# A change to a kernel

A Trainium2 kernel in raw Bass. Each change is traced through the code before it is run; then its result is given, and at the end why.

## The inputs

The reference program's inputs, by name, type and shape:

~~~text
x: float32 [1, 256, 256]
ctx_1024: float32 [1, 4096, 256]
mask_BxS2_bf1: bool [1, 4096]
L0_xattn_ln_x_g: float32 [256]
L0_xattn_ln_x_b: float32 [256]
L0_xattn_ln_l_g: float32 [256]
L0_xattn_ln_l_b: float32 [256]
L0_xattn_qn_g: float32 [64]
L0_xattn_kn_g: float32 [64]
L0_xattn_Wq: float32 [256, 1024]
L0_xattn_Wkv: float32 [256, 2048]
L0_xattn_Wout: float32 [1024, 256]
L0_xattn_bout: float32 [256]
L0_attn_Wq: float32 [256, 256]
L0_attn_bq: float32 [256]
L0_attn_Wk: float32 [256, 256]
L0_attn_bk: float32 [256]
L0_attn_Wv: float32 [256, 256]
L0_attn_bv: float32 [256]
L0_attn_Wo: float32 [256, 256]
L0_attn_bo: float32 [256]
L0_attn_Wfc: float32 [256, 256]
L0_attn_bfc: float32 [256]
L0_attn_proj: float32 [44, 16]
L0_ffn_Wg: float32 [256, 8]
L0_ffn_W1: float32 [8, 256, 1024]
L0_ffn_b1: float32 [8, 1024]
L0_ffn_W2: float32 [8, 1024, 256]
L0_ffn_b2: float32 [8, 256]
L0_ffn_Ws1: float32 [256, 1024]
L0_ffn_bs1: float32 [1024]
L0_ffn_Ws2: float32 [1024, 256]
L0_ffn_bs2: float32 [256]
~~~

## The kernel

This version passes the check below. Parts that the changes do not touch are left out, as marked.

~~~python
from contextlib import ExitStack
import concourse.bass as bass
from concourse import mybir
ALU = mybir.AluOpType
ACT = mybir.ActivationFunctionType
AX_X = mybir.AxisListType.X
F32 = mybir.dt.float32
F32R = mybir.dt.float32r
U32 = mybir.dt.uint32
P = 128
D = 256
KD = D // P
NQ = 256
QT = NQ // P
# ... lines 15 to 17 left out
H = 16
# ... lines 19 to 28 left out
DHP = 16
# ... lines 30 to 32 left out
VW = DHP + 1
# ... lines 34 to 94 left out
def perceiver_kernel(nc, a, out):
    with ExitStack() as outer:
        def sem(name):
            return outer.enter_context(nc.semaphore(name))
# ... lines 99 to 101 left out
        ident = keep("ident", [P, P])
# ... lines 103 to 108 left out
        attention(nc, sem, block, a, x_res, ident, ones, neg_half, fw, ew, attended)
        with ExitStack() as scope:
            ew.rest(lambda name, shape, dt=F32: scope.enter_context(nc.sbuf_tensor(name, shape, dt)))
            performer(nc, sem, block, a, x_res, ident, ones, neg_half, fw, ew, attended, performed)
            experts(nc, sem, block, a, x_res, out, ident, neg_half, fw, ew, performed)
# ... lines 114 to 116 left out
        last = nc.tensor.matmul(out, stationary(k, s), moving(k, m), start=n == 0, stop=n == len(terms) - 1)
# ... lines 118 to 121 left out
def attention(nc, sem, block, a, x_res, ident, ones, neg_half, fw, ew, attended):
    FIRST = 2 * NU + 2
    with ExitStack() as ctx:
# ... lines 125 to 142 left out
        q_parts = ring(2, "q_parts", [P, 2, 2, NQ], F32R)
# ... lines 144 to 151 left out
        probs = ring(4, "probs", [P, 2, 2, NQ])
        probs_sum = ring(2, "probs_sum", [P, 2, 2, NQ])
        heads_out, inverse = [affine[b][:].rearrange("p k i n -> p k (i n)") for b in range(2)]
# ... lines 155 to 158 left out
        s_ps = [[ctx.enter_context(nc.psum_tensor(f"s_ps{h}{c}", [P, 2, NQ], F32)) for c in range(2)] for h in range(2)]
        o_ps = [ctx.enter_context(nc.psum_tensor(f"o_ps{b}", [P, 2, NQ], F32)) for b in range(2)]
# ... lines 161 to 179 left out
        kept_done, totals_done, inverse_done, out_kept, y_done, y_added = (
            sem("kept_done"), sem("totals_done"), sem("inverse_done"), sem("out_kept"), sem("y_done"), sem("y_added"))
# ... lines 182 to 260 left out
        def _(sp):
# ... lines 262 to 304 left out
            for h in range(H // KD):
                sp.dma_start(fw.proj_bd[DHP * h:DHP * (h + 1), h, :], a["L0_attn_proj"]).then_inc(fw.proj_in, 16)
# ... lines 307 to 316 left out
        def _(pe):
# ... lines 318 to 332 left out
            def transpose_z(u):
# ... lines 334 to 339 left out
                for k in range(KD):
                    for i in range(2):
                        last = nc.tensor.transpose(zt_ps(u, k)[:, i * P:(i + 1) * P], z[u % 2][:, i, k * P:(k + 1) * P], ident[:])
# ... lines 343 to 354 left out
            def transpose_q(t):
                pe.wait_ge(qn_done, t + 1)
                for i in range(2):
                    for j in range(QT):
                        last = nc.tensor.transpose(q_ps(t, i)[:, j * P:(j + 1) * P], qn[:, j, i, :], ident[:])
                last.then_inc(qt_done, 1)
            def transpose_k(n):
# ... lines 362 to 369 left out
                for j in range(2):
                    last = nc.tensor.transpose(kt_ps(n)[:, j * P:(j + 1) * P], kn_at(n)[:, j].rearrange("p c d -> p (c d)"), ident[:])
# ... lines 372 to 442 left out
            keep_busy(nc, s_ps[1][1][:, 0, 0:P], ident[:], ident[:], 14)
            transpose_z(0)
            keep_busy(nc, s_ps[1][1][:, 0, 0:P], ident[:], ident[:], 12)
# ... lines 446 to 511 left out
            keep_busy(nc, kv_ps[0][:, 0, :], ident[:], fw.w["Wq"][:, 0, :], 2)
        @block.scalar
        def _(act):
# ... lines 515 to 529 left out
            def gain(u):
# ... lines 531 to 543 left out
                nc.scalar.activation(xn[:, 2 * u:2 * u + 2, :, 0, :].rearrange("p i k n -> p k i n"), affine[u % 2][:], ACT.Copy).then_inc(xn_hi, 1)
            def queries_hi(t):
# ... lines 546 to 548 left out
                nc.scalar.activation(wq[:, :, 0, :], wq_raw[:], ACT.Copy).then_inc(wq_hi, 1)
# ... lines 550 to 553 left out
            def keep_qt(t):
                act.wait_ge(qt_done, t + 1)
                nc.scalar.activation(q_parts[t % 2][:, :, 0, :], o_ps[t % 2][:], ACT.Copy, scale=gqk_col[:]).then_inc(qt_hi, 1)
# ... lines 557 to 562 left out
            def keep_raw(n):
                if kn_prior[n] is not None:
                    act.wait_ge(kt_done, kn_prior[n] + 1)
                nc.scalar.activation(kn_at(n).rearrange("p j c d -> p (j c d)"), kv_ps[n % 2][:, 0, :], ACT.Copy).then_inc(raw_done, 1)
            def keep_v(n):
# ... lines 568 to 571 left out
                nc.scalar.activation(v_at(n).rearrange("p j c d -> p (j c d)"), kv_ps[n % 2][:, 1, :],
                                     ACT.Copy, scale=tile_mask[:, t:t + 1]).then_inc(v_kept, 1)
            def keep_kt(n):
# ... lines 575 to 581 left out
                nc.scalar.activation(kt_at(n)[:, 0, :], kt_ps(n), ACT.Copy).then_inc(kt_hi, 1)
# ... lines 583 to 589 left out
            def keep_sums(g):
# ... lines 591 to 593 left out
                if g < NPASS - 1:
                    nc.scalar.activation(heads_out, o_ps[g % 2][:], ACT.Copy).then_inc(kept_done, 1)
                else:
                    for j in range(2):
                        nc.scalar.activation(heads_out[:, j, :], o_ps[g % 2][:, j, :], ACT.Copy).then_inc(kept_done, 1)
            def weights_hi(g):
                act.wait_ge(w_in, 32 * (g + 1))
                nc.scalar.activation(w_quad[g % 2][:, :, 0, :], w_raw[:], ACT.Copy).then_inc(w_hi, 1)
# ... lines 602 to 697 left out
        def _(dve):
# ... lines 699 to 723 left out
            def offset(u):
# ... lines 725 to 728 left out
                nc.vector.scalar_tensor_tensor(mean_off[b][:], mean_var[b][:, 0, 0:1], -1.0, rstd[b][:, 0:1], ALU.mult, ALU.mult).then_inc(off_done, 1)
            def center(u):
# ... lines 731 to 733 left out
                nc.vector.tensor_scalar(z[b][:, 1, :], source(u)[:, 1, :], mean_var[b][:, 1, 0:1], rstd[b][:, 1:2],
                                        ALU.subtract, ALU.mult).then_inc(z_second, 1)
# ... lines 736 to 749 left out
            def scale_q(t):
                dve.wait_ge(q_rms_done, t + 1)
                nc.vector.scalar_tensor_tensor(qn[:].rearrange("p j i (c d) -> p (j i c) d", d=DH),
                                               q_rms[:].unsqueeze(2).to_broadcast([P, 2 * 4, DH]), 1.0 / RMS_FLOOR,
                                               o_ps[t % 2][:].rearrange("p j (h d) -> p (j h) d", d=DH), ALU.min, ALU.mult).then_inc(qn_done, 1)
            def qt_rest(t):
                dve.wait_ge(qt_hi, t + 1)
                nc.vector.scalar_tensor_tensor(q_parts[t % 2][:, :, 1, :], o_ps[t % 2][:], gqk_col[:], q_parts[t % 2][:, :, 0, :].bitcast(F32),
                                               ALU.mult, ALU.subtract).then_inc(qt_lo, 1)
            def scale_k(n):
# ... lines 760 to 768 left out
                nc.vector.scalar_tensor_tensor(kn_at(n), k_rms[n % 2][:].unsqueeze(3).to_broadcast([P, 2, 2, DH]), 1.0 / RMS_FLOOR,
                                               k_rows, ALU.min, ALU.mult).then_inc(kn_done, 1)
            def add_weights(n, c):
# ... lines 772 to 776 left out
                if t == 0:
                    if g >= 2:
                        dve.wait_ge(totals_done, g - 1)
                    nc.vector.tensor_scalar(total, probs_at(n)[:, :, c, :], seen, None, ALU.mult).then_inc(sum_done, 1)
                else:
                    nc.vector.scalar_tensor_tensor(total, probs_at(n)[:, :, c, :], seen, total, ALU.mult, ALU.add).then_inc(sum_done, 1)
# ... lines 783 to 790 left out
            def normalise(g, part):
# ... lines 792 to 795 left out
                nc.vector.reciprocal(inverse[:, j, half], totals_ps(g)[:, j, half]).then_inc(inverse_done, 1)
                dve.wait_ge(inverse_done, 4 * g + part + 1)
                nc.vector.tensor_tensor(heads_out[:, j, half], heads_out[:, j, half], inverse[:, j, half], ALU.mult).then_inc(out_kept, 1)
# ... lines 799 to 803 left out
            def add_heads():
                added = NPASS - 1
                dve.wait_ge(y_added, added)
                for j in range(2):
                    dve.wait_ge(totals_done, NPASS + j)
                    nc.vector.reciprocal(inverse_q[:, j], totals_q(j)).then_inc(inverse_done, 1)
                    dve.wait_ge(inverse_done, 4 * (NPASS - 1) + j + 1)
                    for c in range(2):
                        for i in range(QT):
# ... lines 813 to 815 left out
                            nc.vector.scalar_tensor_tensor(x_res[:, i, :], head_ps(j, c, i), inverse_q[:, j, i, c:c + 1], x_res[:, i, :],
                                                           ALU.mult, ALU.add).then_inc(y_added, 1)
# ... lines 818 to 835 left out
            nc.vector.scalar_tensor_tensor(gqk_col[:], gq_col[:, 0:1], DH ** -0.5, gq_col[:, 1:2], ALU.mult, ALU.mult).then_inc(col_done, 1)
            link(nc.vector.scalar_tensor_tensor(gqk[:], gq[:, 0, :], DH ** -0.5, gq[:, 1, :], ALU.mult, ALU.mult))
# ... lines 838 to 844 left out
            link(nc.vector.scalar_tensor_tensor(bound[:, 0:DH], gqk[:], -1.0, gqk[:], ALU.mult, ALU.max))
# ... lines 846 to 850 left out
            link(nc.vector.tensor_scalar(bound[:, DH + 1:DH + 2], bound[:, DH:DH + 1], float(DH), -EXP_ROOM, ALU.mult, ALU.add))
            nc.vector.tensor_scalar(minus_bound[:], bound[:, DH + 1:DH + 2], 0.0, -1.0, ALU.max, ALU.mult).then_inc(bound_done, 1)
# ... lines 853 to 912 left out
            for e in range(FIRST, STEPS - 4, 4):
# ... lines 914 to 936 left out
                if e == FIRST:
                    dve.wait_ge(bout_in, 16)
                    nc.vector.tensor_tensor(x_res[:], x_res[:], bout[:].unsqueeze(1).to_broadcast([P, QT, D]), ALU.add).then_inc(bout_added, 1)
# ... lines 940 to 964 left out
        def _(pool):
# ... lines 966 to 971 left out
            def root_of(u):
                pool.wait_ge(aggr_done, u + 1)
                if u == 0:
                    nc.gpsimd.tensor_scalar(var_eps[u % 2][:], mean_var[u % 2][:, :, 1], 1.0 + LN_EPS, LN_EPS ** 2, ALU.mult, ALU.add).then_inc(eps_done, 1)
# ... lines 976 to 985 left out
            nc.gpsimd.memset(neg_half[:], -0.5).then_inc(const_done, 1)
            nc.gpsimd.memset(ident[:], 0.0).then_inc(ident_zeroed, 1)
            pool.wait_ge(ident_zeroed, 1)
            nc.gpsimd.affine_select(out=ident[:], in_=ident[:], compare_op=ALU.not_equal, fill=1.0,
                                    base=0, pattern=[[-1, P]], channel_multiplier=1).then_inc(ident_done, 1)
            pool.wait_ge(const_done, 1)
            root_of(0)
            root_of(1)
            nc.gpsimd.memset(ones[:], 1.0).then_inc(const_done, 1)
            root_q(0)
            root_of(2)
            root(0)
            root(1)
            root(2)
            root_of(3)
            root(3)
            root_of(4)
            nc.gpsimd.memset(fw.proj_bd[:], 0.0).then_inc(fw.blocks_zeroed, 1)
            nc.gpsimd.memset(fw.diag_bd[:], 0.5 * DHP ** -0.5).then_inc(fw.blocks_started, 1)
            nc.gpsimd.memset(fw.pair_mask[:], 1.0).then_inc(fw.blocks_started, 1)
            for m in range(FIRST // 2):
                e = 2 * m
                if m:
                    root(e + 2)
                    root(e + 3)
                if m and m + 2 in unit_of:
                    root_of(unit_of[m + 2])
                if m == query_pair(1, 0):
                    root_q(1)
                if m == 10:
                    pool.wait_ge(fw.blocks_started, 2)
                    for k, (tile, pattern, rows_of) in enumerate(((fw.diag_bd, [[-DHP, H // KD]], DHP), (fw.pair_mask, [[-M, 2], [0, VW]], M))):
                        nc.gpsimd.affine_select(out=tile[:], in_=tile[:], compare_op=ALU.is_ge, fill=0.0, base=0,
                                                pattern=pattern, channel_multiplier=1).then_inc(fw.blocks_half, 1)
                        pool.wait_ge(fw.blocks_half, 1 + k)
                        nc.gpsimd.affine_select(out=tile[:], in_=tile[:], compare_op=ALU.is_ge, fill=0.0, base=rows_of - 1,
                                                pattern=[[-s, c] for s, c in pattern], channel_multiplier=-1).then_inc(fw.blocks_done, 1)
            root(FIRST + 2)
            root(FIRST + 3)
            for e in range(FIRST, STEPS - 4, 4):
                root(e + 4)
                root(e + 5)
                if e in query_at:
                    root_q(query_at[e])
                root(e + 6)
                root(e + 7)
def row_norm(nc, dve, own, eps_done, root_done, src, dst, stats, mean_var, var_eps, rstd):
    for j in range(QT):
        last = nc.vector.bn_stats(stats[:, j, :], src[:, j, :])
    last.then_inc(own, 1)
    dve.wait_ge(own, 1)
    for j in range(QT):
        last = nc.vector.bn_aggr(mean_var[:, j, :], stats[:, j, :])
    last.then_inc(own, 1)
    dve.wait_ge(own, 2)
    nc.vector.tensor_scalar_add(var_eps[:], mean_var[:, :, 1], LN_EPS).then_inc(eps_done, 1)
    dve.wait_ge(root_done, 1)
    for j in range(QT):
        last = nc.vector.tensor_scalar(dst[:, j, :], src[:, j, :], mean_var[:, j, 0:1], rstd[:, j:j + 1],
                                       ALU.subtract, ALU.mult)
    return last
def performer(nc, sem, block, a, x_res, ident, ones, neg_half, fw, ew, attended, performed):
    HH = H // KD
    EW = HH * M
    QUERY, KEY = 0, 1
    with ExitStack() as ctx:
        def sb(name, shape, dt=F32):
            return ctx.enter_context(nc.sbuf_tensor("f_" + name, shape, dt))
        w, columns, spread = fw.w, fw.columns, fw.spread
        stats, mean_var, var_eps, rstd = sb("stats", [P, QT, 6]), sb("mean_var", [P, QT, 2]), sb("var_eps", [P, QT]), sb("rstd", [P, QT])
        z, zt = sb("z", [P, QT, D]), sb("zt", [P, KD, NQ])
        proj_bd, diag_bd, pair_mask = fw.proj_bd, fw.diag_bd, fw.pair_mask
        qk_t = sb("qk_t", [P, 2, KD, 2, NQ], F32R)
        proj_p = sb("proj_p", [P, 2, EW], F32R)
        qk_sq = sb("qk_sq", [P, 2, KD, NQ])
        v_one = sb("v_one", [P, QT, H, VW])
        feat_eps = sb("feat_eps", [P, PAIR])
        top = sb("top", [P, 2, QT * KD, HH])
        top_key = sb("top_key", [P, 2, H])
        less = sb("less", [P, 2, QT * KD, HH])
# ... lines 1066 to 1072 stand in the diff
            sem("f_own"), sem("f_eps_done"), sem("f_root_done"), sem("f_z_done"), sem("f_zt_done"), sem("f_zt_kept"))
        k_done, q_done, v_done = sem("f_k_done"), sem("f_q_done"), sem("f_v_done")
        k_kept, q_kept, k_lo, q_lo, v_kept = sem("f_k_kept"), sem("f_q_kept"), sem("f_k_lo"), sem("f_q_lo"), sem("f_v_kept")
        proj_scaled, proj_hi, proj_split, ones_set = sem("f_proj_scaled"), sem("f_proj_hi"), sem("f_proj_split"), sem("f_ones_set")
        k_exponents, q_exponents = sem("f_k_exponents"), sem("f_q_exponents")
        key_tops, key_top, key_top_all = sem("f_key_tops"), sem("f_key_top"), sem("f_key_top_all")
        k_less, q_less, k_shifted, q_shifted = sem("f_k_less"), sem("f_q_less"), sem("f_k_shifted"), sem("f_q_shifted")
        k_feats, q_feats = sem("f_k_feats"), sem("f_q_feats")
# ... lines 1081 to 1086 stand in the diff
        def v_ps(j):
            return ps[:, 2 * j:2 * j + 2, 360:360 + P]
        def bank(n, j, half):
            return (4 if n == QUERY else 0) + 2 * j + half
        def exponents(n, j):
            b = bank(n, j, 0)
            return ps[:, b:b + 2, 0:EW].rearrange("p b (h m) -> p b h m", m=M)
        def fc_ps(j):
            return ps[:, 7 if j else 0, 0:D]
# ... lines 1096 to 1101 stand in the diff
        def _(sp):
            sp.wait_ge(attended, 1)
            sp.dma_start(ew.w1_raw[1][:], a["ffn_W1"][1].rearrange("(k p) f -> p k f", p=P)).then_inc(ew.w1_in[1], 16)
            sp.dma_start(ew.w2_raw[1][:], a["ffn_W2"][1].rearrange("(t p) n -> p t n", p=P)).then_inc(ew.w2_in[1], 16)
        @block.gpsimd
        def _(pool):
            pool.wait_ge(eps_done, 1)
            nc.gpsimd.tensor_tensor(rstd[:], var_eps[:], neg_half[:, 0:QT], ALU.pow).then_inc(root_done, 1)
            pool.wait_ge(ew.w1_hi, 1)
            pool.wait_ge(zt_kept, 1)
            pool.wait_ge(proj_split, 1)
            nc.gpsimd.tensor_tensor(ew.w1_first[:, :, 1, :], ew.w1_raw[0][:], ew.w1_first[:, :, 0, :].bitcast(F32),
                                    ALU.subtract).then_inc(ew.w1_lo, 1)
            pool.wait_ge(key_top, 1)
            nc.gpsimd.partition_all_reduce(top_key[:, 1, :], top_key[:, 0, :], P, bass.bass_isa.ReduceOp.max).then_inc(key_top_all, 1)
            nc.gpsimd.iota(ew.number[:], [[1, E]], base=0, channel_multiplier=0).then_inc(ew.numbered, 1)
        @block.tensor
        def _(pe):
            def busy(bank, count):
                keep_busy(nc, ps[:, bank, 0:D], ident[:], w["Wq"][:, 0, :], count)
            def transposed(n, name, done):
                for half in range(KD):
                    for k in range(KD):
                        last = nc.tensor.matmul(qt_ps(n, half), w[name][:, k, half * P:(half + 1) * P],
                                                zt[:, k, :], start=k == 0, stop=k == KD - 1)
                    last.then_inc(done, 1)
            def exponents_of(n, parts_done, done):
                for j in range(QT):
                    for half in range(KD):
                        if j == 0:
                            pe.wait_ge(parts_done, half + 1)
                        b = ps[:, bank(n, j, half)]
                        part_products(nc, b[:, 0:EW], lambda k, s: qk_t[:, n, half, s, j * P:(j + 1) * P],
                                      lambda k, s: proj_p[:, s, :], 1)
                        last = nc.tensor.matmul(b[:, EW:EW + HH], qk_sq[:, n, half, j * P:(j + 1) * P],
                                                diag_bd[:], start=True, stop=True)
                    last.then_inc(done, 1)
            pe.wait_ge(fw.w_in, 16 * len(w))
            busy(0, 5)
            pe.wait_ge(z_done, 1)
            for k in range(KD):
                for j in range(QT):
                    last = nc.tensor.transpose(ps[:, k, j * P:(j + 1) * P], z[:, j, k * P:(k + 1) * P], ident[:])
            last.then_inc(zt_done, 1)
            busy(7, 2)
            pe.wait_ge(zt_kept, 1)
            transposed(KEY, "Wk", k_done)
            transposed(QUERY, "Wq", q_done)
            pe.wait_ge(proj_split, 1)
            pe.wait_ge(fw.blocks_done, 2)
            exponents_of(KEY, k_lo, k_exponents)
            pe.wait_ge(q_lo, KD)
            exponents_of(QUERY, q_lo, q_exponents)
            pe.wait_ge(key_top, 1)
            for j in range(QT):
                for half in range(KD):
                    for k in range(KD):
                        last = nc.tensor.matmul(v_ps(j)[:, half, :], zt[:, k, j * P:(j + 1) * P], w["Wv"][:, k, half * P:(half + 1) * P],
                                                start=k == 0, stop=k == KD - 1)
            last.then_inc(v_done, 1)
            pe.wait_ge(q_shifted, 1)
            busy(5, 2)
            for j in range(QT):
                pe.wait_ge(q_shifted, 2)
                pe.wait_ge(q_feats, j + 1)
                for g in range(NPAIR):
                    at = g * NQ + j * P
                    last = nc.tensor.transpose(ps[0:PAIR, 4 + at // 512, at % 512:at % 512 + P],
                                               feats[:, QUERY, j, g * PAIR:(g + 1) * PAIR], ident[:])
            last.then_inc(qp_done, 1)
            pe.wait_ge(k_shifted, 1)
            pe.wait_ge(v_kept, 1)
            for j in range(QT):
                nc.tensor.matmul(ps[0:PAIR, 0, 0:NPAIR * 2 * VW], feat_eps[:], v_one[:, j].rearrange("p h d -> p (h d)"),
                                 start=j == 0, stop=False, skip_group_check=True)
            for j in range(QT):
                pe.wait_ge(k_feats, j + 1)
                for g in range(NPAIR):
                    last = nc.tensor.matmul(ps[0:PAIR, 0, g * 2 * VW:(g + 1) * 2 * VW], feats[:, KEY, j, g * PAIR:(g + 1) * PAIR],
                                            v_one[:, j, 2 * g:2 * g + 2, :].rearrange("p h d -> p (h d)"),
                                            start=False, stop=j == QT - 1, skip_group_check=True)
            last.then_inc(context_done, 1)
            busy(1, 1)
            pe.wait_ge(qp_kept, 1)
            pe.wait_ge(context_kept, 1)
            for half in range(KD):
                for g in range(4 * half, 4 * half + 4):
                    last = nc.tensor.matmul(ps[head_rows(g), 1 + half, 0:NQ], k_ctx[:, g].rearrange("f c d -> f (c d)"),
                                            qp_t[:, g * NQ:(g + 1) * NQ], start=True, stop=True, skip_group_check=True,
                                            tile_position=(0, 32 * (g % 4)))
                last.then_inc(sums_done, 1)
            pe.wait_ge(context_kept, 2)
            for half in range(KD):
                for g in range(4 * half, 4 * half + 4):
                    last = nc.tensor.matmul(ps[head_rows(g), 3 + half, 0:NQ], kv_ctx[:, g].rearrange("f c d -> f (c d)"),
# ... lines 1197 to 1204 stand in the diff
                    last = nc.tensor.matmul(ps[:, 5 + half, 0:NQ], w["Wo"][:, k, half * P:(half + 1) * P], o_t[:, k, :],
# ... lines 1206 to 1213 stand in the diff
                    last = nc.tensor.matmul(fc_ps(j), h_t[:, k, j * P:(j + 1) * P], w["Wfc"][:, k, :],
                                            start=False, stop=k == KD - 1)
                    if k == KD - 1:
                        last.then_inc(fc_done, 1)
        @block.scalar
        def _(act):
            act.wait_ge(attended, 1)
            act.wait_ge(ew.w1_in[0], 16)
            nc.scalar.activation(ew.w1_first[:, :, 0, :], ew.w1_raw[0][:], ACT.Copy).then_inc(ew.w1_hi, 1)
            act.wait_ge(ew.w2_in[0], 16)
            nc.scalar.activation(ew.w2_first[:, :, 0, :], ew.w2_raw[0][:], ACT.Copy).then_inc(ew.w2_hi, 1)
            act.wait_ge(fw.bias_in, 16 * 5)
            def parts(n, name, done, kept):
                for half in range(KD):
                    act.wait_ge(done, half + 1)
                    nc.scalar.activation(qk_t[:, n, half, 0, :], qt_ps(n, half), ACT.Identity, bias=columns[name][:, half:half + 1])
                    nc.scalar.activation(qk_sq[:, n, half, :], qt_ps(n, half), ACT.Square,
                                         bias=columns[name][:, half:half + 1]).then_inc(kept, 1)
            def exponentials(n, shifted, done):
                for j in range(QT):
                    act.wait_ge(shifted, j + 1)
                    nc.scalar.activation(feats[:, n, j], feats[:, n, j], ACT.Exp).then_inc(done, 1)
            parts(KEY, "bk", k_done, k_kept)
            parts(QUERY, "bq", q_done, q_kept)
            exponentials(QUERY, q_shifted, q_feats)
            exponentials(KEY, k_shifted, k_feats)
# ... lines 1240 to 1245 stand in the diff
        @block.vector
        def _(dve):
            flat = proj_bd[:].rearrange("p h m -> p (h m)")
            for j in range(QT):
                last = nc.vector.bn_stats(stats[:, j, :], x_res[:, j, :])
            last.then_inc(own, 1)
            dve.wait_ge(own, 1)
            for j in range(QT):
                last = nc.vector.bn_aggr(mean_var[:, j, :], stats[:, j, :])
            last.then_inc(own, 1)
            dve.wait_ge(own, 2)
            nc.vector.tensor_scalar_add(var_eps[:], mean_var[:, :, 1], LN_EPS).then_inc(eps_done, 1)
            dve.wait_ge(fw.proj_in, 16 * HH)
            nc.vector.tensor_scalar_mul(flat, flat, DHP ** -0.25).then_inc(proj_scaled, 1)
            nc.vector.memset(feat_eps[:], FEAT_EPS).then_inc(ones_set, 1)
            dve.wait_ge(root_done, 1)
            for j in range(QT):
                last = nc.vector.tensor_scalar(z[:, j, :], x_res[:, j, :], mean_var[:, j, 0:1], rstd[:, j:j + 1], ALU.subtract, ALU.mult)
            last.then_inc(z_done, 1)
            dve.wait_ge(proj_scaled, 1)
            nc.vector.tensor_copy(proj_p[:, 0, :], flat).then_inc(proj_hi, 1)
            dve.wait_ge(zt_done, 1)
            nc.vector.tensor_copy(zt[:], ps[:, 0:KD, 0:NQ]).then_inc(zt_kept, 1)
            dve.wait_ge(proj_hi, 1)
            nc.vector.tensor_tensor(proj_p[:, 1, :], flat, proj_p[:, 0, :].bitcast(F32), ALU.subtract).then_inc(proj_split, 1)
            nc.vector.memset(v_one[:], 1.0).then_inc(ones_set, 1)
            dve.wait_ge(fw.bias_in, 16 * 5)
            def lo_parts(n, name, kept, done):
                for half in range(KD):
                    dve.wait_ge(kept, half + 1)
                    nc.vector.scalar_tensor_tensor(qk_t[:, n, half, 1, :], qt_ps(n, half), columns[name][:, half:half + 1],
                                                   qk_t[:, n, half, 0, :].bitcast(F32), ALU.add, ALU.subtract).then_inc(done, 1)
            def shift(n, j, done):
                nc.vector.tensor_tensor(feats[:, n, j].rearrange("p (k h m) -> p k h m", k=KD, m=M), exponents(n, j),
                                        less[:, n, 2 * j:2 * j + 2].unsqueeze(3).to_broadcast([P, KD, HH, M]), ALU.subtract).then_inc(done, 1)
            lo_parts(KEY, "bk", k_kept, k_lo)
            lo_parts(QUERY, "bq", q_kept, q_lo)
            for j in range(QT):
                dve.wait_ge(k_exponents, j + 1)
                nc.vector.reduce_max(top[:, KEY, 2 * j:2 * j + 2], exponents(KEY, j), AX_X).then_inc(key_tops, 1)
            dve.wait_ge(key_tops, 2)
            nc.vector.tensor_tensor(top_key[:, 0, :], top[:, KEY, 0:KD].rearrange("p k h -> p (k h)"),
                                    top[:, KEY, KD:2 * KD].rearrange("p k h -> p (k h)"), ALU.max).then_inc(key_top, 1)
            for j in range(QT):
                dve.wait_ge(q_exponents, j + 1)
                last = nc.vector.reduce_max(top[:, QUERY, 2 * j:2 * j + 2], exponents(QUERY, j), AX_X)
            last.then_inc(own, 1)
            dve.wait_ge(own, 3)
            nc.vector.tensor_tensor(less[:, QUERY], diagonal(QUERY), top[:, QUERY], ALU.add).then_inc(q_less, 1)
            dve.wait_ge(q_less, 1)
            for j in range(QT):
                shift(QUERY, j, q_shifted)
            dve.wait_ge(v_done, 1)
            dve.wait_ge(ones_set, 2)
            for j in range(QT):
                last = nc.vector.tensor_tensor(v_one[:, j, :, 0:DHP].rearrange("p (k h) d -> p k h d", k=KD),
                                               v_ps(j).rearrange("p k (h d) -> p k h d", d=DHP),
                                               spread["bv"][:].rearrange("p (k h d) -> p k h d", k=KD, d=DHP), ALU.add)
            last.then_inc(v_kept, 1)
            dve.wait_ge(key_top_all, 1)
            nc.vector.tensor_tensor(less[:, KEY].rearrange("p (j k) h -> p j (k h)", j=QT).rearrange("p j (k h) -> p j k h", k=KD),
                                    diagonal(KEY).rearrange("p (j k) h -> p j k h", j=QT),
                                    top_key[:, 1, :].rearrange("p (k h) -> p k h", k=KD).unsqueeze(1).to_broadcast([P, QT, KD, HH]),
                                    ALU.add).then_inc(k_less, 1)
            dve.wait_ge(k_less, 1)
            for j in range(QT):
                shift(KEY, j, k_shifted)
            dve.wait_ge(qp_done, 1)
            nc.vector.tensor_scalar_add(qp_t[:], ps[0:PAIR, 4:8].rearrange("p b n -> p (b n)"), FEAT_EPS).then_inc(qp_kept, 1)
            dve.wait_ge(fw.blocks_done, 2)
            dve.wait_ge(context_done, 1)
            sums = ps[0:PAIR, 0, 0:NPAIR * 2 * VW].rearrange("p (g c d) -> p g c d", g=NPAIR, d=VW)
            mask = pair_mask[:, :, 0:DHP].unsqueeze(1).to_broadcast([PAIR, NPAIR, 2, DHP])
# ... lines 1319 to 1329 stand in the diff
                                    ALU.subtract).then_inc(ew.w1_lo, 1)
            for j in range(QT):
                dve.wait_ge(fc_done, j + 1)
                last = nc.vector.scalar_tensor_tensor(x_res[:, j, :], fc_ps(j), 0.0, x_res[:, j, :], ALU.max, ALU.add)
            last.then_inc(performed, 1)
            dve.wait_ge(performed, 1)
def experts(nc, sem, block, a, x_res, out, ident, neg_half, fw, ew, performed):
    E1 = E + 1
    BANKS = FT * NQ // 512
    FB = FT // BANKS
    FH = FT // 2
    with ExitStack() as ctx:
        def sb(name, shape, dt=F32):
            return ctx.enter_context(nc.sbuf_tensor("e_" + name, shape, dt))
        def pair(name, shape, dt=F32):
            return [sb(f"{name}{b}", shape, dt) for b in range(2)]
        w1_raw, w2_raw = ew.w1_raw, ew.w2_raw
        b1 = pair("b1_now", [P, FT])
        w1 = [ew.w1_first, ew.w1_second]
        w2 = [ew.w2_first, sb("w2_second", [P, FT, 2, D], F32R)]
        b2 = sb("b2", [E1, D])
        wg = sb("wg", [P, KD, E])
        stats, mean_var, var_eps, rstd = sb("stats", [P, QT, 6]), sb("mean_var", [P, QT, 2]), sb("var_eps", [P, QT]), sb("rstd", [P, QT])
        z, zt = sb("z", [P, QT, D]), sb("zt", [P, KD, NQ])
        zp = sb("zp", [P, KD, 2, NQ], F32R)
        logit_top, neg_top = sb("logit_top", [P, QT, 8]), sb("neg_top", [P, QT])
        gate_exp, gate_sum, gate_inv = sb("gate_exp", [P, QT, E]), sb("gate_sum", [P, QT]), sb("gate_inv", [P, QT])
        gate = sb("gate", [P, QT, E])
        best, best_at = sb("best", [P, QT, 8]), sb("best_at", [P, QT, 8], U32)
        best_f, two = sb("best_f", [P, QT, 2]), sb("two", [P, QT, 4])
        number_f = sb("number_f", [P, E])
        picked = sb("picked", [P, QT, 2, E])
        share = sb("share", [P, QT, E1])
        share_t = sb("share_t", [E1, NQ])
        act_f = sb("act_f", [P, FT, NQ])
        act_p = sb("act_p", [P, 2, FT, NQ], F32R)
        h_ps = ctx.enter_context(nc.psum_tensor("e_h_ps", [P, FT, NQ], F32))
        y_ps = [ctx.enter_context(nc.psum_tensor(f"e_y_ps{b}", [P, QT, D], F32)) for b in range(2)]
        gate_ps = ctx.enter_context(nc.psum_tensor("e_gate_ps", [P, 512], F32))
        bias_ps = ctx.enter_context(nc.psum_tensor("e_bias_ps", [P, QT, D], F32))
        w1_in, w2_in, w1_hi, w1_lo, w2_hi, w2_lo = ew.w1_in, ew.w2_in, ew.w1_hi, ew.w1_lo, ew.w2_hi, ew.w2_lo
        b1_kept, b2_in, wg_in = sem("e_b1_kept"), sem("e_b2_in"), sem("e_wg_in")
        own, eps_done, root_done, z_done, zt_done, zt_kept = (
            sem("e_own"), sem("e_eps_done"), sem("e_root_done"), sem("e_z_done"), sem("e_zt_done"), sem("e_zt_kept"))
        zp_hi, zp_done, logits_done, neg_done, gate_exp_done = (
            sem("e_zp_hi"), sem("e_zp_done"), sem("e_logits_done"), sem("e_neg_done"), sem("e_gate_exp_done"))
        share_done, share_t_done, share_t_kept, bias_done = (
            sem("e_share_done"), sem("e_share_t_done"), sem("e_share_t_kept"), sem("e_bias_done"))
        up_done, silu_done, act_hi, act_lo, down_done, added = (
            sem("e_up_done"), sem("e_silu_done"), sem("e_act_hi"), sem("e_act_lo"), sem("e_down_done"), sem("e_added"))
        first_rows, row_added, stored = sem("e_first_rows"), sem("e_row_added"), sem("e_stored")
        def last_ps(j):
            return y_ps[(E1 - 1) % 2][:, 0, :] if j == 0 else bias_ps[:, 1, :]
        @block.sync
        def _(sp):
            sp.wait_ge(performed, 1)
            sp.dma_start(wg[:], a["L0_ffn_Wg"].rearrange("(k p) e -> p k e", p=P)).then_inc(wg_in, 16)
            sp.dma_start(b2[:], a["ffn_b2"]).then_inc(b2_in, 16)
            def load(t):
                e = bass.ds(t.n, 1)
                sp.wait_ge(w1_lo, t.n - 1)
                sp.dma_start(w1_raw[t.slot][:], a["ffn_W1"][e].rearrange("e (k p) f -> p (e k) f", p=P)).then_inc(w1_in[t.slot], 16)
                sp.wait_ge(w2_lo, t.n - 1)
                sp.dma_start(w2_raw[t.slot][:], a["ffn_W2"][e].rearrange("e (t p) n -> p (e t) n", p=P)).then_inc(w2_in[t.slot], 16)
            run(sp, load, 2, E1, 2)
            rows_out = out.rearrange("o (j p) d -> j p (o d)", p=P)
            for j in range(QT):
                sp.wait_ge(row_added, j + 1)
                sp.dma_start(rows_out[j], x_res[:, j, :]).then_inc(stored, 16)
            sp.wait_ge(stored, 16 * QT)
        @block.gpsimd
        def _(pool):
            pool.wait_ge(eps_done, 1)
            nc.gpsimd.tensor_tensor(rstd[:], var_eps[:], neg_half[:, 0:QT], ALU.pow).then_inc(root_done, 1)
            def lo1(t):
                pool.wait_ge(w1_hi, t.n + 1)
                nc.gpsimd.tensor_tensor(w1[t.slot][:, :, 1, :], w1_raw[t.slot][:], w1[t.slot][:, :, 0, :].bitcast(F32),
                                        ALU.subtract).then_inc(w1_lo, 1)
                biases(t)
            def biases(t):
# ... lines 1410 to 1418 left out
        def _(pe):
            keep_busy(nc, h_ps[:, 4, :], ident[:], fw.w["Wq"][:, 0, :], 7)
            pe.wait_ge(z_done, 1)
            for k in range(KD):
                for j in range(QT):
                    last = nc.tensor.transpose(y_ps[k][:, 0, j * P:(j + 1) * P], z[:, j, k * P:(k + 1) * P], ident[:])
                last.then_inc(zt_done, 1)
            keep_busy(nc, h_ps[:, 4, :], ident[:], fw.w["Wq"][:, 0, :], 2)
# ... lines 1427 to 1477 left out
            for j in range(QT):
                last = nc.tensor.transpose(bias_ps[0:E1, j, 0:P], share[:, j, :], ident[:])
# ... lines 1480 to 1489 left out
        def _(act):
            def hi1(t):
# ... lines 1492 to 1494 left out
                nc.scalar.activation(w1[t.slot][:, :, 0, :], w1_raw[t.slot][:], ACT.Copy).then_inc(w1_hi, 1)
            def hi2(t):
# ... lines 1497 to 1499 left out
                nc.scalar.activation(w2[t.slot][:, :, 0, :], w2_raw[t.slot][:], ACT.Copy).then_inc(w2_hi, 1)
# ... lines 1501 to 1514 left out
            nc.scalar.activation(zp[:, 1, 0, :], y_ps[1][:, 0, :], ACT.Copy).then_inc(zp_hi, 1)
            act.wait_ge(zt_kept, 1)
            nc.scalar.activation(zp[:, 0, 0, :], y_ps[0][:, 0, :], ACT.Copy).then_inc(zp_hi, 1)
# ... lines 1518 to 1527 left out
        def _(dve):
# ... lines 1529 to 1546 left out
            def add(t):
# ... lines 1548 to 1550 left out
                for j in range(QT):
                    last = nc.vector.scalar_tensor_tensor(x_res[:, j, :], y_ps[t.slot][:, j, :], share[:, j, bass.ds(t.n, 1)],
                                                          x_res[:, j, :], ALU.mult, ALU.add)
# ... lines 1554 to 1573 left out
            link(nc.vector.reciprocal(gate_inv[:], gate_sum[:]))
            for j in range(QT):
                link(nc.vector.tensor_scalar(gate[:, j, :], gate_exp[:, j, :], gate_inv[:, j:j + 1], None, ALU.mult))
# ... lines 1577 to 1581 left out
            link(nc.vector.reciprocal(two[:, :, 1], two[:, :, 0]))
            link(nc.vector.memset(share[:], SHARED))
            for j in range(QT):
                link(nc.vector.tensor_scalar(two[:, j, 2:4], best[:, j, 0:2], two[:, j, 1:2], None, ALU.mult))
                for c in range(2):
                    link(nc.vector.tensor_scalar(picked[:, j, c, :], number_f[:], best_f[:, j, c:c + 1],
                                                 two[:, j, 2 + c:3 + c], ALU.is_equal, ALU.mult))
# ... lines 1589 to 1606 left out
            for j in range(QT):
# ... lines 1608 to 1611 left out
                nc.vector.scalar_tensor_tensor(x_res[:, j, :], last_ps(j), share[:, j, E1 - 1:E1],
                                               x_res[:, j, :], ALU.mult, ALU.add).then_inc(row_added, 1)
def kernel(**inputs):
# ... lines 1615 to 1621 left out
    out = nc.dram_tensor("out", (1, NQ, D), F32, kind="ExternalOutput").ap()
# ... lines 1623 to 1635 left out
~~~

## The check

Each version is built for the chip and then run in the instruction-level simulator with its race detector on. The run must end, and the outputs must be finite and agree with the reference within bounds. A version can fail by a data race, a semaphore race, a deadlock, NaN or inf, wrong values, a read of memory that it has not written, or a refusal by the build. The simulator fills memory that was never written with NaN and refuses most reads of bytes that still belong to an earlier tile.

## Change 1, to the kernel above

~~~diff
--- before.py
+++ after.py
@@ -1066,7 +1066,9 @@
         feats = sb("feats", [P, 2, QT, KD * EW])
         kv_ctx, k_ctx = sb("kv_ctx", [PAIR, NPAIR, 2, DHP]), sb("k_ctx", [PAIR, NPAIR, 2, DHP])
         qp_t = sb("qp_t", [PAIR, NPAIR * NQ])
-        inverse = sb("inverse", [P, KD, NQ])
+        sums_s, o_s = sb("sums_s", [P, KD, NQ]), sb("o_s", [P, KD, NQ])
+        inverse = sb("inverse", [P, KD, QT, HH])
+        inverse_rows = sb("inverse_rows", [P, KD, QT, HH, DHP])
         o_t, h_t = sb("o_t", [P, KD, NQ]), sb("h_t", [P, KD, NQ])
         ps = ctx.enter_context(nc.psum_tensor("f_ps", [P, 8, 512], F32))
         own, eps_done, root_done, z_done, zt_done, zt_kept = (
@@ -1081,6 +1083,8 @@
         context_done, qp_done, context_kept, qp_kept = (
             sem("f_context_done"), sem("f_qp_done"), sem("f_context_kept"), sem("f_qp_kept"))
         sums_done, o_done, inverse_done, ot_kept = sem("f_sums_done"), sem("f_o_done"), sem("f_inverse_done"), sem("f_ot_kept")
+        sums_kept, sums_turned, inverse_spread, inverse_turned, o_kept = (
+            sem("f_sums_kept"), sem("f_sums_turned"), sem("f_inverse_spread"), sem("f_inverse_turned"), sem("f_o_kept"))
         ht_done, ht_kept, fc_done = sem("f_ht_done"), sem("f_ht_kept"), sem("f_fc_done")
         def qt_ps(n, half):
             return ps[:, (6 if n == QUERY else 4) + half, 0:NQ]
@@ -1096,6 +1100,8 @@
         def diagonal(n):
             b = bank(n, 0, 0)
             return ps[:, b:b + 4, EW:EW + HH]
+        def sums_by_query(half):
+            return ps[:, 1 + half, NQ:2 * NQ]
         def head_rows(g):
             return slice(32 * (g % 4), 32 * (g % 4 + 1))
         @block.sync
@@ -1197,8 +1203,19 @@
                                             qp_t[:, g * NQ:(g + 1) * NQ], start=True, stop=True, skip_group_check=True,
                                             tile_position=(0, 32 * (g % 4)))
                 last.then_inc(o_done, 1)
+                pe.wait_ge(sums_kept, half + 1)
+                for j in range(QT):
+                    last = nc.tensor.transpose(sums_by_query(half)[:, j * P:(j + 1) * P], sums_s[:, half, j * P:(j + 1) * P], ident[:])
+                last.then_inc(sums_turned, 1)
             for j in range(QT):
                 nc.tensor.matmul(fc_ps(j), ones[0:1, :], spread["bfc"][0:1, :], start=True, stop=False)
+            for half in range(KD):
+                pe.wait_ge(inverse_spread, half + 1)
+                for j in range(QT):
+                    last = nc.tensor.transpose(ps[:, 1 + half, j * P:(j + 1) * P],
+                                               inverse_rows[:, half, j].rearrange("p h d -> p (h d)"), ident[:])
+                last.then_inc(inverse_turned, 1)
+            busy(5, 1)
             for k in range(KD):
                 pe.wait_ge(ot_kept, k + 1)
                 for half in range(KD):
@@ -1206,8 +1223,6 @@
                                             start=k == 0, stop=k == KD - 1)
                     if k == KD - 1:
                         last.then_inc(ht_done, 1)
-                if k == 0:
-                    busy(3, 2)
             for k in range(KD):
                 pe.wait_ge(ht_kept, k + 1)
                 for j in range(QT):
@@ -1240,6 +1255,12 @@
             act.wait_ge(ew.w1_in[1], 16)
             nc.scalar.activation(ew.w1_second[:, :, 0, :], ew.w1_raw[1][:], ACT.Copy).then_inc(ew.w1_hi, 1)
             for half in range(KD):
+                act.wait_ge(sums_done, half + 1)
+                nc.scalar.activation(sums_s[:, half, :], ps[:, 1 + half, 0:NQ], ACT.Copy).then_inc(sums_kept, 1)
+            for half in range(KD):
+                act.wait_ge(o_done, half + 1)
+                nc.scalar.activation(o_s[:, half, :], ps[:, 3 + half, 0:NQ], ACT.Copy).then_inc(o_kept, 1)
+            for half in range(KD):
                 act.wait_ge(ht_done, half + 1)
                 nc.scalar.activation(h_t[:, half, :], ps[:, 5 + half, 0:NQ], ACT.Identity,
                                      bias=columns["bo"][:, half:half + 1]).then_inc(ht_kept, 1)
@@ -1319,11 +1340,15 @@
             nc.vector.tensor_tensor(k_ctx[:], sums[:, :, :, DHP:VW].to_broadcast([PAIR, NPAIR, 2, DHP]), mask, ALU.mult).then_inc(context_kept, 1)
             nc.vector.tensor_tensor(kv_ctx[:], sums[:, :, :, 0:DHP], mask, ALU.mult).then_inc(context_kept, 1)
             for half in range(KD):
-                dve.wait_ge(sums_done, half + 1)
-                nc.vector.reciprocal(inverse[:, half, :], ps[:, 1 + half, 0:NQ]).then_inc(inverse_done, 1)
+                dve.wait_ge(sums_turned, half + 1)
+                by_query = sums_by_query(half).rearrange("p (j h d) -> p j h d", j=QT, d=DHP)
+                nc.vector.reciprocal(inverse[:, half], by_query[:, :, :, 0]).then_inc(inverse_done, 1)
                 dve.wait_ge(inverse_done, half + 1)
-                dve.wait_ge(o_done, half + 1)
-                nc.vector.tensor_tensor(o_t[:, half, :], ps[:, 3 + half, 0:NQ], inverse[:, half, :], ALU.mult).then_inc(ot_kept, 1)
+                nc.vector.tensor_copy(inverse_rows[:, half], inverse[:, half].unsqueeze(3).to_broadcast([P, QT, HH, DHP])).then_inc(inverse_spread, 1)
+            for half in range(KD):
+                dve.wait_ge(inverse_turned, half + 1)
+                dve.wait_ge(o_kept, half + 1)
+                nc.vector.tensor_tensor(o_t[:, half, :], o_s[:, half, :], ps[:, 1 + half, 0:NQ], ALU.mult).then_inc(ot_kept, 1)
             dve.wait_ge(ew.w1_hi, 2)
             dve.wait_ge(ew.w1_lo, 1)
             nc.vector.tensor_tensor(ew.w1_second[:, :, 1, :], ew.w1_raw[1][:], ew.w1_second[:, :, 0, :].bitcast(F32),
~~~

### Trace

1. The hunks, in order.
 - Tensors: `inverse` shrinks to [P, 2, 2, 8]. `sums_s`, `o_s` and `inverse_rows` are added.
 - Semaphores: five are added, `sums_kept`, `sums_turned`, `inverse_spread`, `inverse_turned`, `o_kept`.
 - `sums_by_query(half)` names bank 1+half, columns 256:512.
 - Tensor queue: four transposes of `sums_s`, four of `inverse_rows` into bank 1+half columns 0:256, and `busy(5, 1)`. `busy(3, 2)` is removed.
 - Scalar queue: two copies of sums (banks 1, 2) and two of o (banks 3, 4).
 - Vector queue: reciprocal of the turned sums, a spreading copy, then the product of `o_s` and bank 1+half.

2. Space. HH = 16 // 2 = 8. `sums_s`, `o_s` and `inverse_rows` are 2048 B per partition each and `inverse` falls from 2048 to 128, so growth is 6144 + 128 - 2048 = 4224 B. Performer tensors whose shapes can be formed come to about 50 KiB. The expert staging shapes are left out, so a full total cannot be formed; nothing printed puts it near 208 KiB. The semaphore total also depends on left-out lines; the Trainium skill gives 256 per core and the growth is 5.

3. Shapes and values. For half 0, pairs g = 0..3 write rows 0:32, 32:64, 64:96 and 96:128 of bank 1. `k_ctx[:, g]` has 2 × 16 columns, with one sum repeated over the 16. Row r thus holds the sum of head r // 16, and all 128 rows are written before `sums_done`. Transposing block j gives [query, row] at columns 256 + 128j. The rearrange is j=2, h=8, d=16, product 256. Index d = 0 takes one real sum per head, shape [P, 2, 8], matching `inverse[:, half]`. Does the return path restore the layout? `inverse_rows[:, half, j]` flattens to 8 × 16 = 128 columns in h-d order, and its transpose puts head r // 16 at row r, query along the free axis at 128j. That is the layout the old `inverse` had, and `o_s` keeps row r and query order. The values match.

4. Operand legality. Transposes read fp32 SBUF and write fp32 PSUM, 128 × 128 each. The Scalar copies read PSUM and write SBUF. The reciprocal reads one strided PSUM input. The product takes `o_s` from SBUF and only one tensor from PSUM, so the one-PSUM-input rule in the Trainium skill's PSUM page is kept. The spreading copy is P × 2 × 8 × 16 with a zero-step source. All legal.

5. Bank 1 by hand. The sums matmuls write columns 0:256, `sums_done` = 1. Scalar waits 1, reads, `sums_kept` = 1. Meanwhile the Tensor queue writes bank 2 and then bank 3. Can the transpose into columns 256:512 meet the Scalar read in the same bank? `pe.wait_ge(sums_kept, half + 1)` stands before it. Then `sums_turned` = 1 releases the Vector reciprocal. Can the second transpose overwrite bank 1 while that reciprocal reads? It waits `inverse_spread` >= 1, raised by the copy that itself follows `dve.wait_ge(inverse_done, 1)`, so the reciprocal is complete. `inverse_turned` = 1 then releases the product.

6. Bank 2. Sums for half 1 give `sums_done` = 2 and the Scalar copy gives `sums_kept` = 2. This read can run while bank 1 receives transposes; the banks differ. The o matmuls of half 1 use bank 4, then the wait for 2 precedes the transposes into bank 2. The reciprocal of half 1 reads bank 2 while the return transpose of half 0 writes bank 1, again different banks. Return transposes into bank 2 wait `inverse_spread` >= 2. The product of half 0 on bank 1 may overlap those writes to bank 2 without conflict.

7. Banks 3 and 4. Scalar reads bank 3 after `o_done` = 1, while the Tensor queue may be on banks 4, 1, 2, 0, 7 or 5. Would a write still land in bank 3? The old `busy(3, 2)` is gone and no later performer matmul targets 3 or 4. Bank 4 is read after `o_done` = 2, with nothing of the performer written there afterwards. `busy(5, 1)` writes bank 5, last read by the `qp_t` instruction; the Tensor queue passed `pe.wait_ge(qp_kept, 1)` before. The next `5 + half` matmul uses `start=k == 0`, which overwrites.

8. Open accumulation. `fc_ps` starts groups in banks 0 and 7 with `stop=False`. The inserted transposes hit banks 1 and 2, and busy hits 5. A clear covers only its own bank per the Trainium skill's PSUM page, so the bias seed survives until the `start=False` matmuls. The reads of bank 0 for `kv_ctx` ended at `context_kept` = 2, waited before the o matmuls.

9. Older contents of columns 256:512 in banks 1 and 2 are key exponents, key diagonal terms and V. All are consumed before: the context matmuls wait `v_kept` and `k_feats` up to 2, and `k_feats` = 2 follows both key shifts.

10. Deadlock. Scalar order is `w1_second`, sums 1, sums 2, o 1, o 2, h_t. Does Tensor need anything that sits behind a later Scalar wait? `sums_done` reaches 2 before the first `sums_kept` wait, so both sums copies run. `o_done` = 2 needs only `sums_kept` = 1. The `w1_in[1]` transfer waits only `attended`. Vector: `sums_turned` 1 and 2, both spreads, then `inverse_turned` 1 and 2 with `o_kept`. Tensor waits both spreads before any `ot_kept`. In `for half`, the products come after both spreads, so no cycle forms. Each new semaphore ends at 2 with one incrementing engine.

11. Removed Vector waits on `sums_done` and `o_done`: the Vector queue no longer reads those originals. `sums_turned` implies the sums, and `o_kept` implies o. `o_t` still reaches Tensor by `ot_kept`. The expert phase first writes `h_ps[:, 4, :]`. Should it reuse bank 2, the last reader there is the product of half 1, and Tensor waited `ot_kept` = 2 earlier in program order.

12. Weighing. No fault was found in layout, banks, counts or progress. The riskiest new access is the return transpose into bank 1+half, over both the Scalar-read columns and the bank the reciprocal reads. `pe.wait_ge(inverse_spread, half + 1)`, with the earlier `sums_kept` wait, closes it. Left over are the unformed SBUF and semaphore totals. The forecast is a pass.

Verdict before the run: it passes the check (chance of passing: 88 in 100).

### Result

The version passed the check.

## Why change 1 passed

A near version failed with a data race:

~~~text
PsumBankConflict: PSUM bank conflict (core 0): PE WRITE(f_ps) and the earlier Activation READ(f_ps) both use PSUM bank 3, partitions 0-31, and nothing orders them: the earlier instruction is Activation instruction #843 and engine PE is only synchronized with Activation instructions through #842.
Prior Instruction I-10202 : ACT Activation wait:S[f_o_done]>=1 out=[dt.float32@f_o_s_set:[[512, 128], [1, 256]]] in=[dt.float32@f_ps_set+1536:[[4096, 128], [1, 256]], 0, 1, 0] func=ActivationFunctionType.Copy  update:S[f_o_kept]++1
[cut]
~~~

From that version to this one:

~~~diff
--- before.py
+++ after.py
@@ -1216,5 +1216,5 @@
                                                inverse_rows[:, half, j].rearrange("p h d -> p (h d)"), ident[:])
                 last.then_inc(inverse_turned, 1)
-            busy(3, 1)
+            busy(5, 1)
             for k in range(KD):
                 pe.wait_ge(ot_kept, k + 1)
~~~

The easiest place to break is the filler matmul after the return transposes. Before it, the Tensor queue has waited for `sums_kept` up to 2 and `inverse_spread` up to 2, but not for `o_kept`. Scalar may then still be copying `ps[:, 3 + half, 0:NQ]` into `o_s`. `busy(5, 1)` keeps the filler out of banks 3 and 4. Bank 5's last reader is the Vector instruction that writes `qp_t`, and `pe.wait_ge(qp_kept, 1)` came earlier.

The near version differs only in `busy(3, 1)`. Its message names a PE write and an Activation read of bank 3. That read, #843, is the copy that raises `f_o_kept`, while PE is synchronized only through #842, which fits the second `sums_kept` copy. The message's rule is that two engines on one PSUM bank and the same 32-partition quadrant need an order; the Trainium skill's PSUM page says such an overlap raises an error on the chip.

In the old kernel `busy(3, 2)` stood after `pe.wait_ge(ot_kept, k + 1)` at k = 0, and `ot_kept` = 1 came from the instruction that read bank 3.

The transposes into bank 1+half are held by `sums_kept` and then `inverse_spread`, which follows the reciprocal.

The trace in hindsight. Step 7 decided the exposed place: it saw that Scalar may still read bank 3 while the Tensor queue moves on, that no later performer matmul targets 3 or 4, and that bank 5 is free after `qp_kept`. Step 12 named the return transpose as riskiest; the near run shows the filler's bank was as exposed, though step 7 had closed it. Recounted: growth is 3 × 2048 + 128 - 2048 = 4224 B, and each new semaphore ends at 2. Step 2's figure of about 50 KiB rests on the left-out value of M, and its SBUF and semaphore totals stayed open; the build settled both. The result also settles the progress argument of step 10.

To carry over. When a read of a PSUM bank moves to another engine, check every later write to that bank, filler matmuls included, against a wait that covers the new reader's completion.
